# A change to a kernel

A Trainium2 kernel in raw Bass. Each change is traced through the code before it is run; then its result is given, and at the end why.

## The inputs

From the reference program:

~~~python
kernel_name = 'mk_adaln_d1_jaxref_r8_47ba79'
~~~

The reference program's inputs, by name, type and shape:

~~~text
L0_attn_x: float32 [2, 1024, 128]
L0_attn_Wq: float32 [128, 1024]
L0_attn_Wk: float32 [128, 256]
L0_attn_Wv: float32 [128, 256]
L0_attn_Wo: float32 [1024, 128]
L0_ffn_wqkv: float32 [2, 128, 1536]
L0_ffn_q_scale: float32 [2, 64]
L0_ffn_k_scale: float32 [2, 64]
L0_ffn_wo: float32 [2, 512, 128]
L0_ffn_ln_g: float32 [2, 128]
L0_ffn_ln_b: float32 [2, 128]
L0_ffn_w1: float32 [2, 128, 682]
L0_ffn_b1: float32 [2, 682]
L0_ffn_w2: float32 [2, 341, 128]
L0_ffn_b2: float32 [2, 128]
L0_c: float32 [2, 128]
L0_wmod: float32 [128, 768]
~~~

## The kernel

This version passes the check below. Parts that the changes do not touch are left out, as marked.

~~~python
import math
from contextlib import ExitStack
import concourse.bass as bass
import numpy as np
# ... lines 5 to 10 stand in the diff
P = 128
B, N, D = 2, 1024, 128
TB = N // P
T = B * TB
H, KV, HD = 16, 4, 64
PAIRS = H // 2
GROUP = H // KV
HEADS = B * H
QW, KW = H * HD, KV * HD
DEPTH, FH, WIN = 2, 8, 64
INNER = FH * HD
HID = int(D * 4 * 2 / 3)
HC = -(-HID // P)
HLAST = HID - (HC - 1) * P
EPS = 1e-5
BIG = 3e38
POOL_SUMS = (0, 1, 2, 4, 6)
DVE_SUMS = (3, 5, 7)
MLP_STEP, LAYER_STEPS = T + 3, 2 * T + 2
AHEAD = 2
def shape_constants():
    f = np.float32
    pos = np.arange(N, dtype=f)
    inv = (f(1.0) / f(10000.0) ** (np.arange(0, HD, 2, dtype=f) / f(HD))).astype(f)
    ang = (pos[:, None] * inv[None, :]).astype(f).astype(np.float64)
    cos, sin = np.cos(ang).astype(f), np.sin(ang).astype(f)
    rope = np.stack([np.concatenate([cos, cos], 1), np.concatenate([sin, -sin], 1)], 1)
    half = np.arange(0, HD, 2, dtype=f)
    base = ((half + f(0.4 * HD)) / f(1.4 * HD)).astype(f)
    power = ((pos - f(N // 2)) / f(WIN // 2)).astype(f)
    scale = np.power(base[None, :].astype(np.float64), power[:, None].astype(np.float64))
    xc, xs = [], []
    for s in (8.0 * scale, 1.0 / scale):
        xc.append(np.concatenate([cos * s, cos * s], 1))
        xs.append(np.concatenate([sin * s, -sin * s], 1))
    xpos = np.stack([np.concatenate(xc, 1), np.concatenate(xs, 1)], 1).astype(f)
    start = 2.0 ** (-2.0 ** (-(math.log2(H) - 3)))
    slopes = np.array([start * start ** i for i in range(H)])
    far = np.arange(N) - (N - 1)
    bias = slopes[None, :, None] * far.reshape(TB, P).T[:, None, :]
    i = (np.arange(P) % WIN)[:, None]
    j = np.arange(2 * WIN)[None, :]
    seen = (j <= i + WIN) & (j >= i)
    mask = np.zeros((P, TB, 2 * WIN), f)
    mask[:] = np.where(seen, 0.0, -1e30)[:, None, :]
    mask[:WIN, 0, :WIN] = -1e30
    return {
        "ident": np.eye(P, dtype=f),
        "rope": rope.astype(f),
        "xpos": xpos,
        "far": far.astype(f)[None, :],
        "slope": np.tile(slopes.astype(f)[None, :], (P, B)),
        "keybias": np.tile(bias.astype(f), (1, B, 1)),
        "mask": mask,
    }
def need(eng, sem, count):
    if count > 0:
        eng.wait_ge(sem, count)
def over_tiles(stages, tiles=T):
# ... lines 70 to 73 left out
def adaln_block(nc, x, wq, wk, wv, wo, f_wqkv, f_qs, f_ks, f_wo, f_lg, f_lb, f_w1, f_b1, f_w2, f_b2,
# ... lines 75 to 79 left out
    with ExitStack() as whole:
# ... lines 81 to 83 left out
        def sem(name):
            early_sems.append(nc.alloc_semaphore(name))
            return early_sems[-1]
        early_sems = []
        sb = sb_in(whole)
        psum = whole.enter_context(nc.psum_tensor("psum", [P, 8, 512], F32))
        def banks(a, n=1):
            return psum[:, a:a + n, :].rearrange("p b c -> p (b c)")
        X = sb("X", [P, T, D])
        XF = sb("XF", [P, T, D])
        ident = sb("ident", [P, P])
        rows = sb("rows", [P, B, 4, D])
        minus_half = sb("minus_half", [P, 2 * FH])
# ... lines 97 to 99 left out
        fw_qkv = sb("fw_qkv", [P, DEPTH, 3 * INNER])
        fw_o = sb("fw_o", [P, DEPTH, FH // 2, D])
# ... lines 102 to 106 left out
        sb = sb_in(ahead, "right")
# ... lines 108 to 128 left out
        with ExitStack() as ph:
# ... lines 130 to 146 left out
            raw = sb("raw", [P, 2, H + KV, HD])
# ... lines 148 to 174 left out
            cos_done = sem("cos_done")
# ... lines 176 to 189 left out
            ps_qk = banks(0, 3)[:, 0:QW + KW].rearrange("p (h d) -> p h d", d=HD)
# ... lines 191 to 193 left out
            with nc.Block() as block:
                @block.sync
                def _(sp):
# ... lines 197 to 199 left out
                    sp.dma_start(ident[:, :], ident_d).then_inc(ld_ident, 16)
# ... lines 201 to 204 left out
                    sp.dma_start(X[:, TB:T, :], x[1].rearrange("(t p) d -> p t d", p=P)).then_inc(ld_x[1], 16)
# ... lines 206 to 209 left out
                    late(fw_qkv[:, :, :], f_wqkv.rearrange("l p n -> p l n"))
                    late(fw_o[:, :, :, :], f_wo.rearrange("l (j p) n -> p l j n", p=P))
# ... lines 212 to 245 left out
                def _(pool):
                    def ln_rstd(t, s):
                        need(pool, ln_step, 2 * t + 2)
                        need(pool, xn_done, t - 1)
                        pool.tensor_scalar(var_eps[:, s, :], mv[:, s, 1:2], EPS, None, ALU.add).then_inc(eps_done, 1)
                        need(pool, eps_done, t + 1)
                        pool.tensor_tensor(rstd[:, s, :], var_eps[:, s, :], minus_half[:, 0:1], ALU.pow).then_inc(rstd_done, 1)
                    def sin_part(t, s):
# ... lines 254 to 256 left out
                        sin = rope[:, t % TB, 1, :][:, None, :].to_broadcast([P, H + KV, HD])
                        pool.tensor_tensor(t2[:, s], raw[:, s], sin, ALU.mult).then_inc(sin_done, 1)
                    pool.memset(minus_half[:, :], -0.5).then_inc(half_set, 1)
# ... lines 260 to 262 left out
                def _(act):
                    act.wait_ge(ld_c, 16)
                    act.activation(ec[:, :], cT[:, :], ACT.Exp, scale=-1.0).then_inc(ec_done, 1)
                    def modulate(t, s):
# ... lines 267 to 270 left out
                        act.activation(hT[:, s, :], ps_x, ACT.Identity, bias=cols[:, t // TB, 0:1],
                                       scale=cols[:, t // TB, 1:2]).then_inc(hT_done, 1)
# ... lines 273 to 276 left out
                    def take_raw(t, s):
                        need(act, qkv_done, t + 1)
                        need(act, cos_done, t - 1)
                        need(act, sin_done, t - 1)
                        act.activation(raw[:, s], ps_qk, ACT.Copy).then_inc(raw_done, 1)
# ... lines 282 to 287 left out
                    def high_parts(t, s):
                        need(act, sum_done, 2 * t + 2)
                        need(act, tr_done, NTR * (t - 1))
                        act.activation(qs_[:, s, :, 0:HD], qk[:, s, 0:H, :], ACT.Copy, scale=HD ** -0.5)\
# ... lines 292 to 295 left out
                def _(dve):
                    dve.wait_ge(ec_done, 1)
                    dve.tensor_scalar(ec[:, :], ec[:, :], 1.0, None, ALU.add).then_inc(silu_step, 1)
# ... lines 299 to 302 left out
                    dve.tensor_tensor(silu[:, :], cT[:, :], ec[:, :], ALU.mult).then_inc(silu_step, 1)
                    dve.wait_ge(silu_step, 3)
                    for b in range(B):
                        dve.tensor_copy(silu_wide[:, b, :], silu[:, b:b + 1].to_broadcast([P, P])).then_inc(wide_done, 1)
# ... lines 307 to 309 left out
                    dve.tensor_scalar(cols[:, :, 1], mod_ps[:, 1, :], 1.0, None, ALU.add).then_inc(mod_step, 1)
                    def make_rows(b, s):
# ... lines 312 to 314 left out
                        dve.tensor_scalar(guard[:, b, 0, :, :], gates, 0.0, 2.0, ALU.is_ge, ALU.mult)\
# ... lines 316 to 318 left out
                        dve.scalar_tensor_tensor(guard[:, b, 1, :, :], gates, -1.0, guard[:, b, 1, :, :],
                                                 ALU.mult, ALU.max).then_inc(const_step, 1)
                        dve.wait_ge(const_step, 3 + 3 * b)
                        dve.scalar_tensor_tensor(rows[:, b, 0:4:3, :], guard[:, b, 0, :, :], -1.0,
                                                 guard[:, b, 1, :, :], ALU.add, ALU.mult).then_inc(mod_step, 1)
                        dve.tensor_copy(rows[:, b, 1, :], ps[:, 1, :]).then_inc(mod_step, 1)
                        dve.tensor_scalar(rows[:, b, 2, :], ps[:, 2, :], 1.0, None, ALU.add).then_inc(mod_step, 1)
# ... lines 326 to 334 left out
                    def ln_apply(t, s):
                        need(dve, rstd_done, t + 1)
                        need(dve, xT_done, t - 1)
                        dve.tensor_scalar(xn[:, s, :], X[:, t, :], mv[:, s, 0:1], rstd[:, s, :],
                                          ALU.subtract, ALU.mult).then_inc(xn_done, 1)
                    def cos_part(t, s):
# ... lines 341 to 343 left out
                        cos = rope[:, t % TB, 0, :][:, None, :].to_broadcast([P, H + KV, HD])
                        dve.tensor_tensor(t1[:, :, :], raw[:, s], cos, ALU.mult).then_inc(cos_done, 1)
                    def rotated(t, s):
                        need(dve, cos_done, t + 1)
# ... lines 348 to 351 left out
                        dve.tensor_tensor(qk[:, s, :, 0:m], t1[:, :, 0:m], t2[:, s, :, m:HD], ALU.add)\
                            .then_inc(sum_done, 1)
                        dve.tensor_tensor(qk[:, s, :, m:HD], t1[:, :, m:HD], t2[:, s, :, 0:m], ALU.add)\
                            .then_inc(sum_done, 1)
                    def low_parts(t, s):
                        need(dve, high_done, 2 * t + 2)
                        need(dve, tr_done, NTR * (t - 1))
                        dve.scalar_tensor_tensor(qs_[:, s, :, HD:P], qk[:, s, 0:H, :], HD ** -0.5,
                                                 qs_[:, s, :, 0:HD].bitcast(F32), ALU.mult, ALU.subtract)\
# ... lines 361 to 366 left out
                def _(pe):
# ... lines 368 to 379 left out
                    def x_transposed(t, s):
                        need(pe, xn_done, t + 1)
                        need(pe, hT_done, t)
                        pe.transpose(ps_x, xn[:, s, :], ident[:, :]).then_inc(xT_done, 1)
# ... lines 384 to 392 left out
                    def split_transposed(t, s):
                        pe.wait_ge(mod_step, 2 + 3 * B)
                        need(pe, low_done, 2 * t + 2)
                        for g in range(NTR):
                            need(pe, tr_copied, NTR * t + g - 2)
                            for j in range(4):
                                h = 4 * g + j
                                src = qs_[:, s, h, :] if h < H else ks_[:, s, h - H, :]
                                last = pe.transpose(banks(4 + (NTR * t + g) % 3)[:, j * P:(j + 1) * P], src.bitcast(F32),
                                                    ident[:, :])
                            last.then_inc(tr_done, 1)
                    over_tiles([(project, 2), (x_transposed, 1), (split_transposed, 5)])
        fsb = sb_in(whole)
        xpos = fsb("xpos_sb", [P, DEPTH, TB, 2, 2, HD])
        mask = fsb("mask_sb", [P, 2, 2 * WIN])
        scale_row = fsb("scale_row", [P, DEPTH, 2, HD])
        ld_tab = whole.enter_context(nc.semaphore("ld_tab"))
        LD_TAB = 16 * 3
        def scale_tables(pool, l, a, b):
            tables = xpos[:, l, a:b].rearrange("p t s q d -> p (t s) (q d)")
            pool.wait_ge(ld_tab, LD_TAB * (l + 1))
            scales = scale_row[:, l].rearrange("p q d -> p (q d)")[:, None, :].to_broadcast([P, 2 * (b - a), 2 * HD])
            pool.tensor_tensor(tables, tables, scales, ALU.mult)
        mid = ExitStack()
        mv = fsb("mv_o", [P, T, 2])
        rstd = fsb("rstd_o", [P, T, 1])
        var_eps = fsb("var_eps_o", [P, T, 1])
        xf_done, res_step, rstd_done, eps_done, mod_step = (
            whole.enter_context(nc.semaphore(name)) for name in
            ("xf_done_o", "res_step", "rstd_done_o", "eps_done_o", "mod_step_o"))
        sb = sb_in(mid)
# ... lines 424 to 437 left out
        def residual(dve, t):
            s = t % 2
            need(dve, proj_done, t // 4 * 4 + 4 if t < TB else t + 1)
            dve.tensor_tensor(y[:, s, :], projected(t), rows[:, t // TB, ga, :], ALU.mult).then_inc(res_step, 1)
            dve.wait_ge(res_step, 4 * t + 1)
            dve.tensor_tensor(X[:, t, :], X[:, t, :], y[:, s, :], ALU.add).then_inc(res_step, 1)
# ... lines 444 to 447 left out
        def second_rstd(pool, t):
            need(pool, res_step, 4 * t + 4)
            pool.tensor_scalar(var_eps[:, t, :], mv[:, t, 1:2], EPS, None, ALU.add).then_inc(eps_done, 1)
            need(pool, eps_done, t + 1)
            need(pool, rstd_done, t)
            pool.tensor_tensor(rstd[:, t, :], var_eps[:, t, :], minus_half[:, 0:1], ALU.pow).then_inc(rstd_done, 1)
        def modulate_out(dve, t):
# ... lines 455 to 457 left out
            dve.tensor_scalar(xn[:, s, :], X[:, t, :], mv[:, t, 0:1], rstd[:, t, :], ALU.subtract, ALU.mult)\
                .then_inc(mod_step, 1)
            dve.wait_ge(mod_step, 2 * t + 1)
            dve.tensor_tensor(xn[:, s, :], xn[:, s, :], rows[:, t // TB, cbr, :], ALU.mult).then_inc(mod_step, 1)
        def shifted_out(dve, t):
            need(dve, mod_step, 2 * t + 2)
            dve.tensor_tensor(XF[:, t, :], xn[:, t % 2, :], rows[:, t // TB, sbr, :], ALU.add).then_inc(xf_done, 1)
        DQ = N // 4
        with ExitStack() as ph:
# ... lines 467 to 469 left out
            junk = sb("junk", [P, N], mybir.dt.bfloat16)
            M = sb("M", [P, 2, TB])
            mrow = sb("mrow", [TB, 2, P], F32R)
            E = sb("E", [P, 4, N])
            sum_p, sum_d = (xpos[:, n].rearrange("p t s q d -> p (t s q d)").rearrange("p (s n) -> p s n", n=N)
                            for n in range(2))
            den_sb = XF[:, TB + 2:TB + 2 + DQ // P, :].rearrange("p t d -> p (t d)")
            den_inv = XF[:, TB:TB + DQ // P, :].rearrange("p t d -> p (t d)")
            inv_wide = XF[:, TB + 4:TB + 8, :].rearrange("p t d -> p (t d)")
            ones = sb("ones_m", [P, 32])
            zero_rows, one_rows = E[HD:P, 2, :], E[HD:P, 3, :]
# ... lines 481 to 486 left out
            max_done = sem("max_done")
# ... lines 488 to 490 left out
            exp_done = sem("exp_done")
# ... lines 492 to 507 left out
            with nc.Block() as block:
# ... lines 509 to 548 left out
                def _(pool):
                    def head(i):
                        s = i % 2
                        need(pool, den_mm, i - 1)
                        for n, k in enumerate(POOL_SUMS[1:]):
                            need(pool, exp_done, TB * i + k + 1)
                            need(pool, sum_p_done, NP * i + n)
                            first = E[:, POOL_SUMS[0], :] if n == 0 else sum_p[:, s, :]
                            pool.tensor_tensor(sum_p[:, s, :], first, E[:, k % 4, :], ALU.add)\
# ... lines 558 to 560 left out
                        pool.tensor_tensor(sum_p[:, s, :], sum_p[:, s, :], sum_d[:, s, :], ALU.add)\
# ... lines 562 to 572 left out
                def _(act):
                    act.wait_ge(ld_const, 48)
                    def alibi_row(i, s):
                        need(act, max_done, TB * (i - 1))
                        act.activation(alibi[:, s, :], far[:, :], ACT.Identity,
                                       scale=slope[:, i:i + 1])\
# ... lines 579 to 587 left out
                    def head(i):
                        for k in range(TB):
# ... lines 590 to 601 left out
                            act.activation(E[:, k % 4, :], scores(k % 2), ACT.Exp, bias=kb).then_inc(exp_done, 1)
# ... lines 603 to 617 left out
                def _(dve):
                    def max_step(i, s, k):
# ... lines 620 to 623 left out
                        need(dve, max_done, TB * i + k)
                        dve.tensor_tensor_reduce(junk[:, :], banks(max_bank(i, k), 2), alibi[:, s, :], -1.0, BIG, ALU.add, ALU.min,
                                                 M[:, s, k:k + 1]).then_inc(max_done, 1)
                    def sum_step(i, s, n):
                        k = DVE_SUMS[n + 1]
                        need(dve, exp_done, TB * i + k + 1)
# ... lines 630 to 632 left out
                        first = E[:, DVE_SUMS[0] % 4, :] if n == 0 else sum_d[:, s, :]
                        dve.tensor_tensor(sum_d[:, s, :], first, E[:, k % 4, :], ALU.add).then_inc(sum_d_done, 1)
# ... lines 635 to 639 left out
                    def divide(i, ch):
# ... lines 641 to 644 left out
                        dve.tensor_tensor(dst, banks(6 + i % 2)[a:a + HD, :], inv_wide[a:a + HD, :], ALU.mult)\
# ... lines 646 to 673 left out
                def _(pe):
                    def max_step(i, k):
# ... lines 676 to 681 left out
                        need(pe, max_done, TB * i + k - (2 if i < 2 else 0))
# ... lines 683 to 689 left out
                    def turn_m(i, s):
                        need(pe, max_done, TB * (i + 1))
                        pe.transpose(banks(m_bank(i))[0:TB, 0:P], M[:, s, :], ident[:, :]).then_inc(m_turned, 1)
                    def qk_step(i, k, chunks=(0, 1)):
# ... lines 694 to 697 left out
                        need(pe, exp_done, TB * i + k - 1)
                        if i == 0 and k < 2:
                            pe.wait_ge(qb_filled, 4)
                            pe.wait_ge(max_done, 2 * TB - 2 + k)
# ... lines 702 to 709 left out
                    def pv_step(i, k):
                        g = (i // GROUP) % 2
                        need(pe, exp_done, TB * i + k + 1)
                        if k == 0:
                            need(pe, o_done, 2 * (i - 1))
                        for ch in range(2):
                            last = pe.matmul(banks(6 + i % 2)[HD * ch:HD * ch + HD, :], V[:, g, k, :],
                                             E[:, k % 4, ch * 512:(ch + 1) * 512], start=(k == 0), stop=(k == TB - 1))
# ... lines 718 to 725 left out
                    def small_products(i):
# ... lines 727 to 729 left out
                        need(pe, max_done, min(TB * (i + 2) + 2, TB * HEADS))
# ... lines 731 to 748 left out
                                pv_step(i - 1, TB - 1)
                            pv_step(i, k)
                            if i + 2 < HEADS:
                                max_step(i + 2, k + 1)
                    for i in range(2):
                        for k in range(TB):
                            max_step(i, k)
                            if (i, k) == (1, 2):
                                turn_m(0, 0)
                    for i in range(HEADS):
                        head(i)
                    pv_step(HEADS - 1, TB - 1)
                    pe.wait_ge(loaded_late, 16 * len(late_loads))
                    pe.wait_ge(exp_done, TB * HEADS)
                    pe.wait_ge(o_done, 2 * H)
                    for t in range(2):
                        project_out(pe, t)
                    pe.wait_ge(den_taken, HEADS - 1)
                    denominators(HEADS - 1, (HEADS - 1) % 2)
                    for t in range(2, TB):
                        project_out(pe, t)
        early_sems.remove(loaded_late)
        nc.clear_and_free_semaphores(early_sems)
        with nc.Block() as block:
            @block.sync
            def _(sp):
                sp.dma_start(mask[:, :, :], mask_d[:, 0:2, :]).then_inc(ld_mask, 16)
                for l in range(DEPTH):
                    sp.dma_start(scale_row[:, l, 0, :], f_qs[l].partition_broadcast(P)).then_inc(ld_tab, 16)
                    sp.dma_start(scale_row[:, l, 1, :], f_ks[l].partition_broadcast(P)).then_inc(ld_tab, 16)
                    sp.dma_start(xpos[:, l].rearrange("p t s q d -> p t (s q d)"),
                                 xpos_d.rearrange("(t p) s x -> p t (s x)", p=P)).then_inc(ld_tab, 16)
                    if l == 0:
                        sp.wait_ge(ld_tab, LD_TAB)
                sp.wait_ge(ld_mask, 16)
            @block.gpsimd
            def _(pool):
                for t in range(EARLY, T):
                    second_rstd(pool, t)
                    if T - TB <= t < T:
                        scale_tables(pool, 0, t - TB, t - TB + 1)
            @block.tensor
            def _(pe):
                for t in range(TB, T):
                    project_out(pe, t)
            @block.vector
            def _(dve):
                for t in range(EARLY, T):
                    residual(dve, t)
# ... lines 798 to 803 stand in the diff
            if name not in buffers:
                buffers[name] = fsb(name, shape, dt)
            return buffers[name]
        def new_sem(name):
            return whole.enter_context(nc.semaphore(name))
        xn = fsb("xn_o", [P, 2, D])
        def modulation(dve):
            return [(lambda t, s: shifted_out(dve, t), 1), (lambda t, s: modulate_out(dve, t), 0)]
        parts = [({"vector": modulation}, 0)]
# ... lines 813 to 819 stand in the diff
            before = {**att_sems, **{name: mlp_sems[name] for name in ("gelu_done", "u_done", "xf_done")}}
            parts += [(attention, LAYER_STEPS * l + AHEAD), (mlp, LAYER_STEPS * l + MLP_STEP + AHEAD)]
        def stages(engine, handle):
            return [(fn, lag + first) for part, first in parts if engine in part for fn, lag in part[engine](handle)]
        with nc.Block() as block:
            @block.sync
            def _(sp):
                over_tiles(stages("sync", sp))
                for s in range(2):
                    sp.wait_ge(mlp_sems[f"res_out{s}"], 16 * (T // 2))
            @block.gpsimd
            def _(pool):
                over_tiles(stages("gpsimd", pool))
            @block.scalar
            def _(act):
                over_tiles(stages("scalar", act))
            @block.vector
            def _(dve):
                over_tiles(stages("vector", dve))
# ... lines 839 to 845 stand in the diff
    def sem(name):
        sems[name] = new_sem(f"{name}_a{l}")
        return sems[name]
    NH = 2 * FH
    HR = 8
    hT = sb("hT_att", [P, HR, P + 1])
# ... lines 852 to 858 stand in the diff
    qk = sb("qk_att", [P, 2, NH, HD])
    v = sb("v_att", [P, 2, INNER])
# ... lines 861 to 867 stand in the diff
    den_inv = sb("den_inv_att", [P, 2, FH])
    EN = sb("EN_att", [P, 2, FH, 2 * WIN])
# ... lines 870 to 882 stand in the diff
    sum_done = sem("sum_done")
    qk_done = sem("qk_done")
    qk_turned = sem("qk_turned")
    qkT_done = sem("qkT_done")
    scores_done = sem("scores_done")
    max_done = sem("max_done")
    exp_done = sem("exp_done")
    inv_done = sem("inv_done")
    norm_done = sem("norm_done")
    e_turned = sem("e_turned")
    eT_done = sem("eT_done")
    v_proj = sem("v_proj")
    v_done = sem("v_done")
    vp_in = [sem("vp_in0"), sem("vp_in1")]
    pv_done = sem("pv_done")
    oT_done = sem("oT_done")
    out_proj = sem("out_proj")
    xa_done = sem("xa_done")
    xs_in = [sem(f"xs_in{b}") for b in range(B)]
    ps_qk = banks(0, 2).rearrange("p (h d) -> p h d", d=HD)
    ps_x = banks(7)[:, 0:P]
    PROJECT, NORMS, FINISH, SCORES, SOFTMAX, TURN_E, PV, OUT = 1, 2, 3, 4, 5, 6, 7, 8
    def sync(sp):
        if l == 0:
            sp.wait_ge(cleared, 1)
        def shift_v(t, s):
            need(sp, v_done, t + 1)
            need(sp, pv_done, t - 1)
            sp.dma_start(vp[0:WIN, s, :], v[WIN:P, 1 - s, :]).then_inc(vp_in[s], 16)
            sp.dma_start(vp[WIN:P, s, :], v[0:WIN, s, :]).then_inc(vp_in[s], 16)
        def shift_x(t, s):
            need(sp, xa_done, t + 1)
            sp.dma_start(XS[1:P, t, :], XA[0:P - 1, t, D // 2:D]).then_inc(xs_in[t // TB], 16)
            if t % TB > 0:
                sp.dma_start(XS[0:1, t, :], XA[P - 1:P, t - 1, D // 2:D]).then_inc(xs_in[t // TB], 16)
        return [(shift_v, TURN_E), (shift_x, OUT)]
    def gpsimd(pool):
        def square(t, s):
            need(pool, raw_done, t + 1)
            need(pool, ss_done, t)
            pool.tensor_tensor(sq[:, :, :], raw[:, s], raw[:, s], ALU.mult).then_inc(sq_done, 1)
        def sin_part(t, s):
            need(pool, sum_done, 2 * (t - 1))
            sin = xpos[:, t % TB, 1, :, :][:, :, None, :].to_broadcast([P, 2, FH, HD])
            pool.tensor_tensor(t2[:, s].rearrange("p (q h) d -> p q h d", q=2),
                               raw[:, s].rearrange("p (q h) d -> p q h d", q=2), sin, ALU.mult)\
# ... lines 929 to 939 stand in the diff
            act.wait_ge(cleared, 1)
        def take_oT(t, s):
            need(act, pv_done, t + 1)
            need(act, out_proj, t - 1)
            act.activation(oT[:, s], banks(7).rearrange("p (j c) -> p j c", c=P), ACT.Copy)\
                .then_inc(oT_done, 1)
        def take_v(t, s):
            need(act, v_proj, t + 1)
            need(act, pv_done, t - 1)
            if t > 0:
                act.wait_ge(vp_in[1 - s], 32 * ((t - 1) // 2 + 1))
            act.activation(v[:, s, :], banks(2), ACT.Copy).then_inc(v_done, 1)
        def take_qkT(t, s):
            need(act, qk_turned, 2 * t + 1)
            need(act, scores_done, t - 1)
            act.activation(qT[:, s, :, :], banks(3).rearrange("p (j c) -> p j c", c=P), ACT.Copy)\
                .then_inc(qkT_done, 1)
            need(act, qkT_done, 3 * t)
            if l > 0 and t == 0:
                act.wait_ge(before["qkT_done"], 3 * T)
            act.activation(kT[:, s, :, 0:WIN], kT[:, 1 - s, :, P:P + WIN], ACT.Copy).then_inc(qkT_done, 1)
            need(act, qk_turned, 2 * t + 2)
            act.activation(kT[:, s, :, WIN:WIN + P], banks(4).rearrange("p (j c) -> p j c", c=P), ACT.Copy)\
                .then_inc(qkT_done, 1)
        def take_hT(t, s):
            need(act, v_proj, t - HR + 1)
            need(act, x_turned, t + 1)
            need(act, hT_done, 3 * t)
            if l > 0 and t == 0:
                act.wait_ge(before["hT_done"], 3 * T)
            act.activation(hT[HD:P, t % HR, 0:1], hT[HD:P, (t - 1) % HR, P:P + 1], ACT.Copy,
                           scale=0.0 if t % TB == 0 else 1.0).then_inc(hT_done, 1)
            act.activation(hT[0:HD, t % HR, 0:P], ps_x[0:HD, :], ACT.Copy).then_inc(hT_done, 1)
# ... lines 973 to 982 stand in the diff
            need(act, sin_done, t - 1)
            act.activation(raw[:, s], ps_qk, ACT.Copy).then_inc(raw_done, 1)
        def take_eT(t, s):
            need(act, pv_done, t - 1)
            for n in range(2):
                need(act, e_turned, 2 * t + n + 1)
                act.activation(ET[:, s, 4 * n:4 * n + 4, :], banks(3 + n).rearrange("p (h c) -> p h c", c=P),
                               ACT.Copy).then_inc(eT_done, 1)
        return ([(take_oT, OUT), (take_v, TURN_E), (take_qkT, SCORES), (take_hT, 0),
                    (exponentials, SOFTMAX), (take_raw, PROJECT), (take_eT, TURN_E)])
    def vector(dve):
        if l == 0:
            dve.memset(kT[:, 1, :, P:P + WIN], 0.0)
            dve.memset(v[WIN:P, 1, :], 0.0)
# ... lines 997 to 1009 stand in the diff
            dve.tensor_tensor(XA[:, t, :], banks(2)[:, 0:D], XF[:, t, :], ALU.add).then_inc(xa_done, 1)
        def finish(t, s):
            need(dve, cos_done, t + 1)
            need(dve, sin_done, t + 1)
            need(dve, qk_turned, 2 * (t - 1))
            m = HD // 2
            dve.tensor_tensor(qk[:, s, :, 0:m], t1[:, :, 0:m], t2[:, s, :, m:HD], ALU.add).then_inc(sum_done, 1)
            dve.tensor_tensor(qk[:, s, :, m:HD], t1[:, :, m:HD], t2[:, s, :, 0:m], ALU.add).then_inc(sum_done, 1)
            need(dve, sum_done, 2 * (t + 1))
            need(dve, rinv_done, t + 1)
            dve.tensor_tensor(qk[:, s], qk[:, s], rinv[:, s, :][:, :, None].to_broadcast([P, NH, HD]),
# ... lines 1021 to 1034 stand in the diff
            need(dve, norm_done, t - 1)
            dve.reciprocal(den_inv[:, s, :], den[:, s, :]).then_inc(inv_done, 1)
            need(dve, inv_done, t + 1)
            need(dve, e_turned, 2 * (t - 1))
            dve.tensor_tensor(EN[:, s, :, :], E[:, s, :, :],
                              den_inv[:, s, :][:, :, None].to_broadcast([P, FH, 2 * WIN]), ALU.mult)\
                .then_inc(norm_done, 1)
        return ([(masked_max, SOFTMAX), (residual, OUT), (finish, FINISH), (square_sums, NORMS),
                    (cos_part, NORMS), (normalise, SOFTMAX)])
    def tensor(pe):
        def turn_qk(t, s):
            need(pe, qk_done, t + 1)
            if l > 0 and t == 0:
                pe.wait_ge(before["gelu_done"], HC * T)
                pe.wait_ge(before["u_done"], HC * T)
            need(pe, qkT_done, 3 * t)
            for n in range(2):
                need(pe, eT_done, 2 * (t + SCORES - 1 - TURN_E) + n + 1)
                for j in range(4):
                    src = qk[:, s, 8 * n + 2 * j:8 * n + 2 * j + 2, :].rearrange("p h d -> p (h d)")
                    last = pe.transpose(banks(3 + n)[:, j * P:(j + 1) * P], src, ident[:, :])
                last.then_inc(qk_turned, 1)
        def project_out(t, s):
            need(pe, oT_done, t + 1)
            need(pe, v_done, min(t + OUT - TURN_E + 1, T))
            need(pe, xa_done, t)
            for j in range(FH // 2):
                last = pe.matmul(banks(2)[:, 0:D], oT[:, s, j, :], fw_o[:, l, j, :], start=(j == 0),
                                 stop=(j == FH // 2 - 1))
            last.then_inc(out_proj, 1)
        def turn_x(t, s):
            pe.wait_ge(before["xf_done"], t + 1)
            need(pe, hT_done, 3 * t)
            need(pe, oT_done, t - OUT + 1)
            pe.transpose(ps_x, XF[:, t, :], ident[:, :]).then_inc(x_turned, 1)
# ... lines 1070 to 1089 stand in the diff
            need(pe, qkT_done, 3 * min(t + TURN_E - SCORES + 1, T))
            need(pe, eT_done, 2 * t)
            for n in range(2):
                for j in range(4):
                    last = pe.transpose(banks(3 + n)[:, j * P:(j + 1) * P], EN[:, s, 4 * n + j, :], ident[:, :])
                last.then_inc(e_turned, 1)
        def multiply_v(t, s):
            need(pe, vp_in[s], 32 * (t // 2 + 1))
            need(pe, hT_done, 3 * min(t + PV + 1, T))
            need(pe, oT_done, t)
            for h in range(FH):
                need(pe, eT_done, 2 * t + h // 4 + 1)
                a = HD * (h % 2)
                for w in range(2):
                    last = pe.matmul(banks(7)[a:a + HD, (h // 2) * P + WIN * w:(h // 2) * P + WIN * w + WIN],
                                     (v if w else vp)[:, s, h * HD:(h + 1) * HD],
                                     ET[:, s, h, WIN * w:WIN * w + WIN], start=True, stop=True)
            last.then_inc(pv_done, 1)
        def project_v(t, s):
            need(pe, v_done, t)
            need(pe, xa_done, t - (OUT - SOFTMAX) + 1)
            if l > 0 and t == 0:
                pe.wait_ge(before["xf_done"], T)
            pe.matmul(banks(2), hT[:, t % HR, 0:P], fw_qkv[:, l, 2 * INNER:3 * INNER], start=True, stop=True)\
                .then_inc(v_proj, 1)
        return ([(turn_qk, SCORES), (project_out, OUT), (turn_x, 0), (project_qk, PROJECT),
                    (multiply_qk, SCORES), (turn_e, TURN_E), (multiply_v, PV), (project_v, SOFTMAX)])
    return sems, {"sync": sync, "gpsimd": gpsimd, "scalar": scalar, "vector": vector, "tensor": tensor}
def gated_mlp(l, psum, sb, new_sem, before, X, XF, XA, XS, ident, minus_half, fw_1, fw_2, fb_1, f_ln, rows, out,
              scale_tables):
    def banks(a, n=1):
        return psum[:, a:a + n, :].rearrange("p b c -> p (b c)")
    sems = {}
    def sem(name):
        sems[name] = new_sem(f"{name}_m{l}")
        return sems[name]
    bn = sb("bn_mlp", [P, 2, 2, 6])
    mv = sb("mv_mlp", [P, 2, 2])
    rstd = sb("rstd_mlp", [P, 2, 1])
    var_eps = sb("var_eps_mlp", [P, 2, 1])
    xn = sb("xn_mlp", [P, 2, D])
    hT = sb("hT_mlp", [P, 2, P])
    gate = sb("gate_mlp", [P, 2, HC, P])
    act_in = sb("act_in_mlp", [P, 2, HC, P])
    y = sb("y_mlp", [P, 2, D])
    res = sb("res_mlp", [P, 2, D])
    ones_set = sem("ones_set")
    def ps_x(s):
# ... lines 1138 to 1159 left out
    def gpsimd(pool):
        def ln_rstd(t, s):
            need(pool, ln_step, 3 * t + 3)
            need(pool, xn_done, 2 * (t - 1))
            pool.tensor_scalar(var_eps[:, s, :], mv[:, s, 1:2], EPS, None, ALU.add).then_inc(eps_done, 1)
            need(pool, eps_done, t + 1)
            pool.tensor_tensor(rstd[:, s, :], var_eps[:, s, :], minus_half[:, 0:1], ALU.pow).then_inc(rstd_done, 1)
# ... lines 1167 to 1169 left out
        def result(t, s):
            need(pool, xf_done, t + 1)
            pool.tensor_tensor(y[:, s, :], XF[:, t, :], rows[:, t // TB, 3, :], ALU.mult).then_inc(y_done, 1)
            need(pool, y_done, t + 1)
            need(pool, res_out[s], 16 * (t // 2))
            pool.tensor_tensor(res[:, s, :], y[:, s, :], X[:, t, :], ALU.add).then_inc(res_done, 1)
        return [(ln_rstd, 0), (result, 6) if last_layer else (tables, 0)]
    def scalar(act):
        def take_hT(t, s):
            need(act, x_turned, t + 1)
            need(act, w1_mm, 2 * (t - 1))
            act.activation(hT[:, s, :], ps_x(s), ACT.Identity, bias=f_ln[:, l, 1:2],
                           scale=f_ln[:, l, 0:1]).then_inc(hT_done, 1)
        def gelu(t, s):
            need(act, w1_mm, 2 * t + 1)
            need(act, u_done, HC * (t - 1))
            for j, n in enumerate(width):
                act.activation(gate[0:n, s, j, :], banks(3 + 2 * s)[0:n, j * P:(j + 1) * P], ACT.Gelu,
                               bias=fb_1[0:n, l, 1, j:j + 1]).then_inc(gelu_done, 1)
        return [(gelu, 3), (take_hT, 2)]
    def vector(dve):
        if l == 0:
            for s in range(2):
                dve.memset(act_in[:, s, HC - 1, :], 1.0).then_inc(ones_set, 1)
        def ln_stats(t, s):
            need(dve, xn_done, 2 * (t - 1))
            dve.wait_ge(before["xa_done"], t + 1)
            dve.wait_ge(before[f"xs_in{t // TB}"], 16 * (2 * TB - 1))
            dve.bn_stats(bn[:, s, 0, :], XA[:, t, 0:D // 2]).then_inc(ln_step, 1)
            dve.bn_stats(bn[:, s, 1, :], XS[:, t, :]).then_inc(ln_step, 1)
            dve.wait_ge(ln_step, 3 * t + 2)
            dve.bn_aggr(mv[:, s, :], bn[:, s, :, :].rearrange("p a b -> p (a b)")).then_inc(ln_step, 1)
        def ln_apply(t, s):
            need(dve, rstd_done, t + 1)
            need(dve, x_turned, t - 1)
            for n, src in enumerate((XA[:, t, 0:D // 2], XS[:, t, :])):
                dve.tensor_scalar(xn[:, s, n * (D // 2):(n + 1) * (D // 2)], src, mv[:, s, 0:1], rstd[:, s, :],
                                  ALU.subtract, ALU.mult).then_inc(xn_done, 1)
        def gated(t, s):
            need(dve, w1_mm, 2 * t + 2)
            if l == 0 and t == 0:
                dve.wait_ge(ones_set, 2)
            need(dve, w2_mm, t - 1)
            for j, n in enumerate(width):
                need(dve, gelu_done, HC * t + j + 1)
                dve.scalar_tensor_tensor(act_in[0:n, s, j, :], banks(4 + 2 * s)[0:n, j * P:(j + 1) * P],
                                         fb_1[0:n, l, 0, j:j + 1], gate[0:n, s, j, :], ALU.add, ALU.mult)\
                    .then_inc(u_done, 1)
        def residual(t, s):
            need(dve, w2_mm, t + 1)
            dve.tensor_tensor(XF[:, t, :], banks(2)[:, 0:D], XA[:, t, :], ALU.add).then_inc(xf_done, 1)
        return [(gated, 4), (ln_apply, 2), (ln_stats, 0), (residual, 5)]
    def tensor(pe):
        def turn_x(t, s):
            need(pe, xn_done, 2 * (t + 1))
            need(pe, hT_done, t - 1)
# ... lines 1226 to 1232 stand in the diff
            for m in range(2):
                need(pe, u_done if m else gelu_done, HC * (t - 1))
                off = 0 if m else HID
                for j, n in enumerate(width):
                    last = pe.matmul(banks(3 + 2 * s + m)[0:n, j * P:(j + 1) * P],
                                     fw_1[:, l, off + j * P:off + j * P + n], hT[:, s, :],
                                     start=True, stop=True)
                last.then_inc(w1_mm, 1)
        def project(t, s):
            need(pe, u_done, HC * (t + 1))
            need(pe, xf_done, t)
            if t == 0:
                pe.wait_ge(before["xa_done"], T)
            for j, n in enumerate(width):
                rows_in = n + (j == HC - 1)
                last = pe.matmul(banks(2)[:, 0:D], act_in[0:rows_in, s, j, :], fw_2[0:rows_in, l, j, :],
                                 start=(j == 0), stop=(j == HC - 1))
            last.then_inc(w2_mm, 1)
        return [(project, 5), (hidden, 3), (turn_x, 2)]
    return sems, {"sync": sync, "gpsimd": gpsimd, "scalar": scalar, "vector": vector, "tensor": tensor}
_INS = ['L0_attn_x', 'L0_attn_Wq', 'L0_attn_Wk', 'L0_attn_Wv', 'L0_attn_Wo', 'L0_ffn_wqkv', 'L0_ffn_q_scale',
        'L0_ffn_k_scale', 'L0_ffn_wo', 'L0_ffn_ln_g', 'L0_ffn_ln_b', 'L0_ffn_w1', 'L0_ffn_b1', 'L0_ffn_w2',
        'L0_ffn_b2', 'L0_c', 'L0_wmod']
_OUTS = [((B, N, D), 'float32')]
def kernel(**inputs):
    import concourse.bacc as bacc
    from concourse.bass_utils import run_bass_kernel_spmd
    nc = bacc.Bacc("TRN2", target_bir_lowering=False, num_devices=1)
    arrays, args = {}, []
    given = {name: np.ascontiguousarray(inputs[name]) for name in _INS} | shape_constants()
    for name, a in given.items():
        arrays[f"in_{name}_dram"] = a
        args.append(nc.dram_tensor(f"in_{name}_dram", a.shape, mybir.dt.from_np(a.dtype), kind="ExternalInput").ap())
    for i, (shape, dtype) in enumerate(_OUTS):
        args.append(nc.dram_tensor(f"out_{i}_dram", shape, mybir.dt.from_np(np.dtype(dtype)),
                                   kind="ExternalOutput").ap())
    adaln_block(nc, *args)
    r = run_bass_kernel_spmd(nc, [arrays], core_ids=[0])
    return r.results[0]["out_0_dram"]
~~~

## The check

Each version is built for the chip and then run in the instruction-level simulator with its race detector on. The run must end, and the outputs must be finite and agree with the reference within bounds. A version can fail by a data race, a semaphore race, a deadlock, NaN or inf, wrong values, a read of memory that it has not written, or a refusal by the build. The simulator fills memory that was never written with NaN and refuses most reads of bytes that still belong to an earlier tile. The race detector takes semaphore waits and drains, with what follows from them, as order. Queue order serves between TensorE's matmuls and transposes, except in the row-tile case below; on another engine it does not order a compute instruction's write after an earlier compute instruction's read, whatever the distance. It also counts as data races, when nothing orders them, two engines on one PSUM bank and 32-partition quadrant, reads included; two matmuls from different row tiles of one tiling mode into one bank and quadrant; and two Pool instructions in which different Q7 cores both read or both write the same 16 partitions, the cores being counted from each operand's start partition. A wait on an engine's compute instruction covers its earlier compute instructions. Most reads of SBUF or PSUM bytes last written under another tensor's name are refused, padding included.

## Change 1, to the kernel above

~~~diff
--- before.py
+++ after.py
@@ -5,6 +5,7 @@
 from concourse import mybir
 F32 = mybir.dt.float32
 F32R = mybir.dt.float32r
+BF16 = mybir.dt.bfloat16
 ALU = mybir.AluOpType
 ACT = mybir.ActivationFunctionType
 AX_X = mybir.AxisListType.X
@@ -798,6 +799,8 @@
         mid.close()
         ahead.close()
         XA = fsb("XA", [P, T, D])
+        mask_b = fsb("mask_b", [P, 2, 2 * WIN], BF16)
+        ident_b = fsb("ident_b", [P, P], BF16)
         XS = fsb("XS", [P, T, D // 2])
         buffers = {}
         def sb(name, shape, dt=F32):
@@ -813,7 +816,7 @@
         before = {"xf_done": xf_done}
         for l in range(DEPTH):
             att_sems, attention = local_attention(l, psum, sb, new_sem, dict(before), XF, XA, XS, ident, minus_half,
-                                                  fw_qkv, fw_o, xpos[:, l], mask)
+                                                  fw_qkv, fw_o, xpos[:, l], mask, mask_b, ident_b)
             before.update(att_sems)
             mlp_sems, mlp = gated_mlp(l, psum, sb, new_sem, dict(before), X, XF, XA, XS, ident, minus_half, fw_1,
                                       fw_2, fb_1, f_ln, rows, out, scale_tables)
@@ -839,7 +842,8 @@
             @block.tensor
             def _(pe):
                 over_tiles(stages("tensor", pe))
-def local_attention(l, psum, sb, new_sem, before, XF, XA, XS, ident, minus_half, fw_qkv, fw_o, xpos, mask):
+def local_attention(l, psum, sb, new_sem, before, XF, XA, XS, ident, minus_half, fw_qkv, fw_o, xpos, mask, mask_b,
+                    ident_b):
     def banks(a, n=1):
         return psum[:, a:a + n, :].rearrange("p b c -> p (b c)")
     sems = {}
@@ -852,7 +856,6 @@
     raw = sb("raw_att", [P, 2, NH, HD])
     sq = sb("sq_att", [P, NH, HD])
     ss = sb("ss_att", [P, 2, NH])
-    ss_up = sb("ss_up_att", [P, 2, NH])
     rinv = sb("rinv_att", [P, 2, NH])
     t1 = sb("t1_att", [P, NH, HD])
     t2 = sb("t2_att", [P, 2, NH, HD])
@@ -861,7 +864,6 @@
     vp = sb("vp_att", [P, 2, INNER])
     qT = sb("qT_att", [P, 2, FH // 2, P])
     kT = sb("kT_att", [P, 2, FH // 2, WIN + P])
-    S = sb("S_att", [P, 2, FH, 2 * WIN])
     nmax = sb("nmax_att", [P, 2, FH])
     E = sb("E_att", [P, 2, FH, 2 * WIN])
     den = sb("den_att", [P, 2, FH])
@@ -870,13 +872,13 @@
     ET = sb("ET_att", [P, 2, FH, P])
     oT = sb("oT_att", [P, 2, FH // 2, P])
     cleared = sem("cleared")
+    narrowed = sem("narrowed")
     x_turned = sem("x_turned")
     hT_done = sem("hT_done")
     qk_proj = sem("qk_proj")
     raw_done = sem("raw_done")
     sq_done = sem("sq_done")
     ss_done = sem("ss_done")
-    up_done = sem("up_done")
     rinv_done = sem("rinv_done")
     sin_done = sem("sin_done")
     cos_done = sem("cos_done")
@@ -929,11 +931,8 @@
                 .then_inc(sin_done, 1)
         def inverse_norms(t, s):
             need(pool, ss_done, t + 1)
-            pool.tensor_scalar(ss_up[:, s, :], ss[:, s, :], 1e-24, None, ALU.max).then_inc(up_done, 1)
-            need(pool, up_done, t + 1)
             need(pool, qk_done, t - 1)
-            pool.tensor_tensor(rinv[:, s, :], ss_up[:, s, :], minus_half[:, 0:NH], ALU.pow)\
-                .then_inc(rinv_done, 1)
+            pool.tensor_scalar(rinv[:, s, :], ss[:, s, :], 1e-24, -0.5, ALU.max, ALU.pow).then_inc(rinv_done, 1)
         return [(square, NORMS), (sin_part, NORMS), (inverse_norms, NORMS)]
     def scalar(act):
         if l == 0:
@@ -973,10 +972,11 @@
             act.activation(hT[HD:P, t % HR, 1:P + 1], ps_x[HD:P, :], ACT.Copy).then_inc(hT_done, 1)
         def exponentials(t, s):
             need(act, norm_done, t - 1)
+            need(act, max_done, t + 1)
             for h in range(FH):
-                need(act, max_done, FH * t + h + 1)
-                act.activation(E[:, s, h, :], S[:, s, h, :], ACT.Exp, bias=nmax[:, s, h:h + 1],
-                               scale=-1.0, accum_out=den[:, s, h:h + 1]).then_inc(exp_done, 1)
+                n = h % 2 * (FH // 2) + h // 2
+                act.activation(E[:, s, h, :], banks(5 + h % 2)[:, (h // 2) * P:(h // 2 + 1) * P], ACT.Exp,
+                               bias=nmax[:, s, n:n + 1], accum_out=den[:, s, h:h + 1]).then_inc(exp_done, 1)
         def take_raw(t, s):
             need(act, qk_proj, t + 1)
             need(act, cos_done, t - 1)
@@ -997,13 +997,13 @@
             for b in range(B):
                 dve.memset(XS[0:1, b * TB, :], 0.0)
             dve.memset(hT[HD:P, HR - 1, P:P + 1], 0.0).then_inc(cleared, 1)
+            dve.tensor_copy(mask_b[:, :, :], mask[:, :, :]).then_inc(narrowed, 1)
+            dve.tensor_copy(ident_b[:, :], ident[:, :]).then_inc(narrowed, 1)
         def masked_max(t, s):
             need(dve, scores_done, t + 1)
             need(dve, exp_done, FH * (t - 1))
-            for h in range(FH):
-                dve.tensor_tensor_reduce(S[:, s, h, :], banks(5 + h % 2)[:, (h // 2) * P:(h // 2 + 1) * P],
-                                         mask[:, min(t % TB, 1), :], -1.0, BIG, ALU.add, ALU.min,
-                                         nmax[:, s, h:h + 1]).then_inc(max_done, 1)
+            dve.tensor_reduce(nmax[:, s, :], banks(5, 2).rearrange("p (h c) -> p h c", c=P), AX_X, ALU.max,
+                              negate=True).then_inc(max_done, 1)
         def residual(t, s):
             need(dve, out_proj, t + 1)
             dve.wait_ge(before["xf_done"], t + 1)
@@ -1021,14 +1021,14 @@
                               ALU.mult).then_inc(qk_done, 1)
         def square_sums(t, s):
             need(dve, sq_done, t + 1)
-            need(dve, up_done, t - 1)
+            need(dve, rinv_done, t - 1)
             dve.tensor_reduce(ss[:, s, :], sq[:, :, :], AX_X, ALU.add).then_inc(ss_done, 1)
         def cos_part(t, s):
             need(dve, raw_done, t + 1)
             need(dve, sum_done, 2 * t)
             cos = xpos[:, t % TB, 0, :, :][:, :, None, :].to_broadcast([P, 2, FH, HD])
             dve.tensor_tensor(t1[:, :, :].rearrange("p (q h) d -> p q h d", q=2),
-                              raw[:, s].rearrange("p (q h) d -> p q h d", q=2), cos, ALU.mult)\
+                              ps_qk.rearrange("p (q h) d -> p q h d", q=2), cos, ALU.mult)\
                 .then_inc(cos_done, 1)
         def normalise(t, s):
             need(dve, exp_done, FH * (t + 1))
@@ -1070,20 +1070,27 @@
         def project_qk(t, s):
             need(pe, hT_done, 3 * (t + 1))
             need(pe, raw_done, t)
+            need(pe, cos_done, t)
             for n in range(2):
                 last = pe.matmul(banks(n), hT[:, t % HR, 0:P], fw_qkv[:, l, n * INNER:(n + 1) * INNER],
                                  start=True, stop=True)
             last.then_inc(qk_proj, 1)
         def multiply_qk(t, s):
             need(pe, qkT_done, 3 * (t + 1))
-            need(pe, max_done, FH * t)
+            need(pe, exp_done, FH * t)
+            if l == 0 and t == 0:
+                pe.wait_ge(narrowed, 2)
+            for n in range(2):
+                pe.matmul(banks(5 + n).rearrange("p (h c) -> p h c", c=P), ident_b[:, :],
+                          mask_b[:, min(t % TB, 1), :][:, None, :].to_broadcast([P, FH // 2, P]),
+                          start=True, stop=False)
             for h in range(FH):
                 a = HD * (h % 2)
                 for w in range(2):
                     last = pe.matmul(banks(5 + h % 2)[WIN * w:WIN * w + WIN, (h // 2) * P:(h // 2 + 1) * P],
                                      qT[a:a + HD, s, h // 2, WIN * w:WIN * w + WIN],
                                      kT[a:a + HD, s, h // 2, WIN * w:WIN * w + 2 * WIN],
-                                     start=True, stop=True)
+                                     start=False, stop=h >= FH - 2, skip_group_check=True)
             last.then_inc(scores_done, 1)
         def turn_e(t, s):
             need(pe, norm_done, t + 1)
@@ -1226,7 +1233,7 @@
             need(pe, gelu_done, HC * (t - 1))
             if t < 2:
                 pe.wait_ge(before["eT_done"], 2 * T)
-                pe.wait_ge(before["max_done"], FH * T)
+                pe.wait_ge(before["exp_done"], FH * T)
             pe.transpose(ps_x(s), xn[:, s, :], ident[:, :]).then_inc(x_turned, 1)
         def hidden(t, s):
             need(pe, hT_done, t + 1)
~~~

### Trace

1. The diff, hunk by hunk.
- `BF16` is added; `mask_b` [P,2,128] and `ident_b` [P,P] are allocated in bf16 between `XA` and `XS`, and passed to `local_attention`.
- `ss_up`, `S` and `up_done` go; `narrowed` comes.
- Pool `inverse_norms`: one `tensor_scalar` with max, then pow.
- ACT `exponentials`: reads PSUM banks 5/6, bias column n, one `max_done` wait.
- DVE prologue: two copies to bf16. `masked_max`: one negated `tensor_reduce`, so `max_done` rises by 1 per tile.
- DVE `square_sums`: waits `rinv_done`. `cos_part`: reads `ps_qk`, banks 0-1.
- PE `project_qk`: gains `cos_done`. `multiply_qk`: waits `exp_done`, writes the mask by matmul, and the scores accumulate.
- MLP `turn_x`: `exp_done` replaces `max_done`.

2. Space and new names. `S` was 2·8·128·4 = 8192 B per partition and `ss_up` 128 B; the new tensors need 512 B and 256 B. Use falls. `mask_b` and `ident_b` are fully written by the two DVE copies before PE passes `pe.wait_ge(narrowed, 2)`. Their source `mask` is loaded in the previous block, which ends with `sp.wait_ge(ld_mask, 16)`; `ident` is loaded far earlier. Later layers only read them on PE, which has already passed that wait. `up_done` makes room for `narrowed`, so the semaphore count stays.

3. Is the mask value right? `ident_b` as stationary and `mask_b` as moving give out[m,n] = mask[m,n]. The entries are 0 or -1e30; products with identity zeros are finite zeros. The moving AP is [P,4,128], a zero-stride repeat, 512 columns, exactly one fp32 bank. Bf16 rounding of -1e30 is harmless, since its exponential is 0. Every row has an unmasked key: rows 0-63 of a batch's first tile keep j in 64..i+64. No row yields 0 as denominator.

4. Do the scores add to the mask? The Trainium skill's PSUM page says a first matmul clears has_written over the bank and the quadrants written, then sets the bits of its columns. The mask matmul covers 128 partitions and 512 columns of bank 5, then of bank 6. Each score matmul has `start=False`, so each adds, once per element: w picks partitions 0-63 or 64-127, h//2 picks 128 columns. Visible scores get 0 + q·k.

5. Row tiles. Even h uses rows 0-63 and bank 5; odd h uses rows 64-127 and bank 6, so the two 64-row tiles never share a bank. The mask matmul uses all 128 rows, another tiling mode. Could it race with the score matmul at rows 64-127 in bank 6? The conflict rule names different row tiles of one mode, and the full tile contains the half tile's rows; TensorE matmuls complete in program order. This holds by the printed rule, though it is a tight spot.

6. Group checking. The mask matmul opens with `start=True, stop=False`; the scores carry `skip_group_check=True`, and heads 6 and 7 give `stop` true, so banks 5 and 6 each receive a closing matmul. Whether a skipped matmul counts as closing the group is not in the printed lines. By the chip's rules `last_mm` has no effect.

7. Column order. `banks(5, 2)` split in 128s gives index 4·bank + slot. For h = 5: bank 6, slot 2, index 6; `n = 5%2*4 + 2` = 6. For h = 0 it is 0, for h = 7 it is 7. The old code computed S = -(score+mask) and its minimum, then exp(-S + nmax). The new one is exp(score+mask - max). Equal, with `negate=True` taken as the negated result.

8. Banks 5/6 between engines, t = 0, 1, 15. `masked_max(t)` waits `scores_done` t+1; `exponentials(t)` waits `max_done` t+1; `multiply_qk(t+1)` waits `exp_done` 8(t+1). For t = 0: 1, 1, 8. For t = 15: 16, 16. PE, DVE and ACT thus take strict turns. Is DVE's read covered when PE writes again? Yes, through `max_done` into ACT and `exp_done` into PE. `nmax[s]` is rewritten at t after `exp_done` 8(t-1), which covers tile t-2. `E[s]` keeps its `norm_done` wait.

9. Banks 0/1. ACT copies first; DVE's `cos_part(t)` follows `raw_done` t+1; PE's `project_qk(t+1)` waits `raw_done` and `cos_done` at t+1. ACT's next read waits `qk_proj`. No overlap. `cos_part` has one PSUM input and one SBUF input, within the limit. `raw` is still guarded against Pool by `sin_done`, and `square` precedes `sin_part` on Pool.

10. Do the new waits form a cycle? At step u, PE `project_qk(u-1)` needs `cos_part(u-2)`, DVE step u. Before it DVE runs `masked_max(u-5)` (scores from step u-1), `residual(u-8)` (PE `project_out`, earlier in PE's step), `finish(u-3)` (PE `turn_qk(u-4)`, also earlier) and `square_sums(u-2)` (Pool `square`, fed by ACT at u-1). None needs PE at or past `project_qk(u-1)`. `multiply_qk(u-4)` needs ACT `exponentials(u-5)`; ACT before that needs `turn_qk(u-4)` and `turn_x(u)`, both ahead on PE, and `masked_max(u-5)`. `over_tiles` is left out; the step-by-lag order is assumed. No cycle appears.

11. Removed waits. `up_done` in `square_sums` guarded `ss` against Pool's reader two tiles back; the reader is now the instruction raising `rinv_done`, and t-1 counts tile t-2. Pool's single instruction keeps `ss_done` and `qk_done`. Its operands (max by 1e-24, power -0.5) are immediates of an engine already doing both operations; the Trainium skill does not say more of pow there. The result equals the two-instruction form.

12. Layer change. MLP `turn_x` waits `exp_done` 8·16 = 128, reached by ACT's last exponential, and `eT_done` 32. So MLP writes of banks 3-6 follow the last reads. Its `ps_x` bank lies in left-out lines. The next attention's banks 5/6 come after `turn_qk`'s `gelu_done` and `u_done` waits. Banks 0/1 of the next layer follow `xf_done`, itself behind `eT_done` 32 and so behind the last `cos_part`. The printed `max_done` waits in attention and the MLP are all converted.

13. Weighing. No printed line yields a race, stall or wrong value. The riskiest new access is ACT's read of banks 5/6 against PE's next mask write, closed by `need(pe, exp_done, FH * t)`. What remains open is the check's view of the group in step 6 and of the mixed row sizes in step 5. The forecast is a pass.

Verdict before the run: it passes the check (chance of passing: 77 in 100).

### Result

The version was refused by the build.

~~~text
AssertionError: tensor_scalar on nc.gpsimd: op0=max and op1=pow must each be one of bypass, add, subtract, mult, max, min, is_equal, is_gt, is_ge, is_le, is_lt, the Pool engine's TENSOR_SCALAR op set (neuron-cc: NCC_IXCG966 "Instruction engine check failed (Pool)"; a bit-vector op pair is a Vector-engine-only form there, NCC_IBIR766). not_equal and the bit-vector ops run on nc.vector.tensor_scalar; divide, pow, mod and abs_max on neither engine's tensor_scalar
  line 833, in adaln_block: @block.gpsimd
  line 835, in _: over_tiles(stages("gpsimd", pool))
  line 74, in over_tiles: fn(step - lag, (step - lag) % 2)
  line 935, in inverse_norms: pool.tensor_scalar(rinv[:, s, :], ss[:, s, :], 1e-24, -0.5, ALU.max, ALU.pow).then_inc(rinv_done, 1)
~~~

## Trying a fix

The message refuses `tensor_scalar` on `nc.gpsimd` because op1=pow is outside the Pool engine's set; op0=max is in it. The changed `inverse_norms` fused max by 1e-24 and power -0.5 into one such instruction. Step 11 took pow as available because Pool already ran it, but every printed pow there is a `tensor_tensor` with `minus_half`. A repair can supply max as `tensor_scalar` and pow as `tensor_tensor`, with a wait between them. Staging the maximum in `rinv` keeps `ss_up` and `up_done` removed. Both instructions then raise `rinv_done`, so tile t ends at 2(t+1): `finish` must wait for that, and `square_sums`, which needs tile t-2 finished, for 2(t-1). No other printed `tensor_scalar` uses pow.

~~~diff
--- before.py
+++ after.py
@@ -933,5 +933,7 @@
             need(pool, ss_done, t + 1)
             need(pool, qk_done, t - 1)
-            pool.tensor_scalar(rinv[:, s, :], ss[:, s, :], 1e-24, -0.5, ALU.max, ALU.pow).then_inc(rinv_done, 1)
+            pool.tensor_scalar(rinv[:, s, :], ss[:, s, :], 1e-24, None, ALU.max).then_inc(rinv_done, 1)
+            need(pool, rinv_done, 2 * t + 1)
+            pool.tensor_tensor(rinv[:, s, :], rinv[:, s, :], minus_half[:, 0:NH], ALU.pow).then_inc(rinv_done, 1)
         return [(square, NORMS), (sin_part, NORMS), (inverse_norms, NORMS)]
     def scalar(act):
@@ -1017,10 +1019,10 @@
             dve.tensor_tensor(qk[:, s, :, m:HD], t1[:, :, m:HD], t2[:, s, :, 0:m], ALU.add).then_inc(sum_done, 1)
             need(dve, sum_done, 2 * (t + 1))
-            need(dve, rinv_done, t + 1)
+            need(dve, rinv_done, 2 * (t + 1))
             dve.tensor_tensor(qk[:, s], qk[:, s], rinv[:, s, :][:, :, None].to_broadcast([P, NH, HD]),
                               ALU.mult).then_inc(qk_done, 1)
         def square_sums(t, s):
             need(dve, sq_done, t + 1)
-            need(dve, rinv_done, t - 1)
+            need(dve, rinv_done, 2 * (t - 1))
             dve.tensor_reduce(ss[:, s, :], sq[:, :, :], AX_X, ALU.add).then_inc(ss_done, 1)
         def cos_part(t, s):
~~~

Both Pool forms occur in the passing kernel, so this refusal should go. `qk_done` t-1 still protects the slot of `rinv` before the maximum overwrites it, and `rinv_done` 2t+1 orders pow after it. The next tile's increments follow `ss_done`, raised after the previous `finish` has waited, so the doubled counts stay unambiguous. The main remaining risk is a fault hidden behind the refusal: the check's view of the accumulation group, or the mixed row sizes in banks 5 and 6. Chance of passing: 72 in 100.

The patched version stopped with an error in the simulator.

~~~text
RuntimeError: Attempt to read from psum tensor psum but that data is in the middle of an accumulation group. 
~~~

### A second try, on top of the first

The build now passes, so the first fault is gone; another that it hid shows. A PSUM read met an accumulation group still open. The message names no bank, but the likely reader is `masked_max`, which takes all of banks 5 and 6. The mask matmul opens 512 columns of each with `stop=False`. Scores carry `stop=h >= FH - 2`, true only for heads 6 and 7: slot 3, columns 384-511. `skip_group_check=True` may keep even those two stops from closing the mask's group. Step 6 left this open. A repair can leave no column open: `stop=True` on the mask and on every score. Accumulation survives, because the written-bits, not `stop`, decide whether a `start=False` matmul adds.

~~~diff
--- before.py
+++ after.py
@@ -1086,5 +1086,5 @@
                 pe.matmul(banks(5 + n).rearrange("p (h c) -> p h c", c=P), ident_b[:, :],
                           mask_b[:, min(t % TB, 1), :][:, None, :].to_broadcast([P, FH // 2, P]),
-                          start=True, stop=False)
+                          start=True, stop=True)
             for h in range(FH):
                 a = HD * (h % 2)
@@ -1093,5 +1093,5 @@
                                      qT[a:a + HD, s, h // 2, WIN * w:WIN * w + WIN],
                                      kT[a:a + HD, s, h // 2, WIN * w:WIN * w + 2 * WIN],
-                                     start=False, stop=h >= FH - 2, skip_group_check=True)
+                                     start=False, stop=True, skip_group_check=True)
             last.then_inc(scores_done, 1)
         def turn_e(t, s):
~~~

The mask's own group now closes, so the read should be accepted. `start=True` on the mask still sets the written-bits, so scores add to it; waits and counts are untouched. The new risk is a `start=False` matmul on a closed group, which `skip_group_check=True` should permit. Mixed row sizes remain a smaller doubt. Chance of passing: 80 in 100.

The patched version passed the check.

The run confirms that the accepted Pool pair and the new stop flags let the patched version pass; it was not run on a chip. The two `stop` edits were not tested apart, so neither is proven alone. The patch cures the refusal and gives up only the fusing of max and power; `ss_up` and `up_done` stay removed. On the chip's rules the `stop` edits leave the sums unchanged, so they answer the check alone. The first try says that `square_sums` needs tile t-2 finished; only that tile's maximum reads `ss`, so a wait for 2t-3 would guard it, and 2(t-1) waits for the power as well. Its claim that the next tile's increments follow the previous `finish` rests on the stage order of `over_tiles`, which is left out.

## Why change 1 failed

Two rules decide the case. An op must lie in the set of the engine's particular instruction, which comes from the build; before the change, power ran as a `tensor_tensor`. The simulator refuses a read of PSUM inside an open accumulation group; before, every score matmul had `start=True, stop=True`. The Trainium skill's PSUM page gives `last_mm` no effect on hardware and allows a synchronised read of a partial sum, so the second is the check's rule.

On a chip. The build refuses this version, so no program exists and nothing reaches a chip.

The trace in hindsight. Step 11 went wrong: "Its operands (max by 1e-24, power -0.5) are immediates of an engine already doing both operations". It checked the operation by engine, not by instruction. `ln_rstd`, `second_rstd` and the old `inverse_norms` each run a `tensor_scalar` with add or max alone before the power. A memset tensor of -0.5, kept in place of an immediate, hinted that `tensor_scalar` would not take pow. The printed code shows this pattern but does not state the op set.

Step 11's reading of the `rinv_done` wait is sound for the version it traced, where that count rose by one per tile; the patched version doubles the count and the waits with it.

Step 6 asked the right question and left it open. The first try's run answered it: with the old flags a group was still open at a read. The chip's view of `last_mm` in that step is right but does not bind the check. 

Step 10 has a slip that did not decide the case: `need(dve, qk_turned, 2 * (t - 1))` at t = u-3 asks for `turn_qk(u-5)`, from PE's step u-1, not `turn_qk(u-4)`.

Step 13 named only steps 5 and 6 as open and so left out the op pair that the build refused. The pass met no objection to the mixed row sizes of step 5.

To carry over. When a change moves an op into another instruction, check it against that instruction's own set on that engine, not against what the engine does in another instruction. A constant tensor such as `minus_half` feeding `ALU.pow` through `tensor_tensor` is a sign that the immediate form may be refused. When several matmuls build one bank, check that every group opened there is closed before the bank is read, even where the chip ignores the closing flag.
